# A change to a kernel

A Trainium2 kernel in Tile for eight cores. Each change is traced through the code before it is run; then its result is given, and at the end why.

## The inputs

From the reference program:

~~~python
kernel_name = 'mk_macaron_d1_jaxref_r8_1f7e15'
_drawn_inputs = setup_float32
def setup_float32(seed: int=0):
    np.random.seed(seed)
    _w = jnp.asarray
    def _L0_attn_setup():
        import jax, jax.numpy as jnp
        import numpy as np
        from math import log2, floor
        HEADS = 16
        DIM_HEAD = 64
        SCALE = DIM_HEAD ** (-0.5)
        def _get_slopes(heads):
            def pow2_slopes(n):
                start = 2 ** (-2 ** (-(log2(n) - 3)))
                return [start * start ** i for i in range(n)]
            if log2(heads).is_integer():
                return pow2_slopes(heads)
            c = 2 ** floor(log2(heads))
            return pow2_slopes(c) + pow2_slopes(2 * c)[0::2][:heads - c]
        key = jax.random.key(0)
        k1, k2, k3 = jax.random.split(key, 3)
        b, n, dim = (2, 256, 128)
        inner = HEADS * DIM_HEAD
        x = jax.random.normal(k1, (b, n, dim), dtype=jnp.float32)
        w_qkv = jax.random.normal(k2, (dim, 3 * inner), dtype=jnp.float32) * dim ** (-0.5)
        w_out = jax.random.normal(k3, (inner, dim), dtype=jnp.float32) * inner ** (-0.5)
        b_out = jnp.zeros((dim,), dtype=jnp.float32)
        return {'x': x, 'w_qkv': w_qkv, 'w_out': w_out, 'b_out': b_out}
    _L0_attn_in = _L0_attn_setup()
    def _L0_ffn_setup():
        import jax, jax.numpy as jnp
        import numpy as np
        import math
        BETA = 0.9
        THRESHOLD = 1.0
        NUM_STEPS = 5
        ALPHA = 2.0
        @jax.custom_vjp
        def spike_fn(u):
            return (u > 0).astype(u.dtype)
        def _spike_fwd(u):
            return (spike_fn(u), u)
        def _spike_bwd(u, g):
            s = jnp.pi / 2.0 * ALPHA * u
            return (g * (ALPHA / 2.0) / (1.0 + s * s),)
        spike_fn.defvjp(_spike_fwd, _spike_bwd)
        key = jax.random.key(0)
        k1, k2, k3 = jax.random.split(key, 3)
        n_embd = 128
        x = jax.random.normal(k1, (4, 256, n_embd), dtype=jnp.float32)
        W_fc = jax.random.normal(k2, (4 * n_embd, n_embd), dtype=jnp.float32) / math.sqrt(n_embd)
        W_proj = jax.random.normal(k3, (n_embd, 4 * n_embd), dtype=jnp.float32) / math.sqrt(4 * n_embd)
        return {'x': x, 'W_fc': W_fc, 'W_proj': W_proj}
    _L0_ffn_in = _L0_ffn_setup()
    _d = {'L0_attn_x': _L0_attn_in['x'], 'L0_attn_w_qkv': _L0_attn_in['w_qkv'], 'L0_attn_w_out': _L0_attn_in['w_out'], 'L0_attn_b_out': _L0_attn_in['b_out'], 'L0_ffn_W_fc': _L0_ffn_in['W_fc'], 'L0_ffn_W_proj': _L0_ffn_in['W_proj']}
    _x0 = _d['L0_attn_x']
    _d['L0_attn_x'] = jax.random.normal(jax.random.fold_in(jax.random.key(0), 1), (16, 512, 128), dtype=_x0.dtype)
    del _x0
    return _d
def setup_float32(seed=0):
    import zlib
    import numpy as np
    out = dict(_drawn_inputs(seed))
    spreads = {'L0_attn_b_out': (0.0, 0.1)}
    factors = {}
    for name, (base, spread) in spreads.items():
        noise = np.random.default_rng([zlib.crc32(name.encode()), seed]).standard_normal(out[name].shape)
        drawn = base * np.exp(spread * noise) if base else spread * noise
        out[name] = jnp.asarray(drawn.astype(out[name].dtype))
    for name, factor in factors.items():
        out[name] = (out[name] * factor).astype(out[name].dtype)
    return out
def setup_inputs():
    return {k: jnp.asarray(v).astype(jnp.bfloat16) for k, v in setup_float32(0).items()}
~~~

## The kernel

This version passes the check below.

~~~python
import math
import numpy as np
import ml_dtypes
import concourse.bass as bass
import concourse.tile as tile
from concourse import mybir
BF = mybir.dt.bfloat16
F32 = mybir.dt.float32
OP = mybir.AluOpType
ACTF = mybir.ActivationFunctionType
NCORES = 8
H = 16
DH = 64
D = 128
NTOK = 512
EPS = 1e-5
VW = 66
HV = 4
def input_shard_spec():
    return {"L0_attn_x": (("core_a", "core_b", "hbm"), None, None)}
def _slopes():
    start = 2.0 ** (-(2.0 ** -(math.log2(H) - 3)))
    return [start * start**i for i in range(H)]
def _spikes(y):
    mem, cnt, reset = 0.0, 0, 0.0
    for _ in range(5):
        reset = 1.0 if mem > 1.0 else 0.0
        mem = 0.9 * mem + y - reset
        cnt += 1 if mem > 1.0 else 0
    return cnt
def _lif_thresholds():
    ts = []
    for k in range(1, 6):
        lo, hi = 0.0, 3.0
        for _ in range(80):
            mid = 0.5 * (lo + hi)
            if _spikes(mid) >= k:
                hi = mid
            else:
                lo = mid
        ts.append(hi)
    return ts
def _alibi_weights():
    sl = np.array(_slopes())
    w = np.zeros((128, 4, H))
    jl = np.arange(128)[:, None]
    for jb in range(4):
        w[:, jb, :HV] = np.exp(sl[None, :HV] * (jl - 127) + 40.0)
        w[:, jb, HV:] = np.exp(sl[None, HV:] * (jb * 128 + jl - 511) + 40.0)
    return w
def kernel(tc, ins, outs):
    nc = tc.nc
    x, wqkv, wout = ins["L0_attn_x"], ins["L0_attn_w_qkv"], ins["L0_attn_w_out"]
    bout, wfc, wproj = ins["L0_attn_b_out"], ins["L0_ffn_W_fc"], ins["L0_ffn_W_proj"]
    out = outs[0]
    thr = _lif_thresholds()
    sl = _slopes()
    aw = _alibi_weights()
    ident_d = nc.inline_tensor(np.eye(128).astype(ml_dtypes.bfloat16), name="ident_c")
    aw_d = nc.inline_tensor(aw.reshape(128, 64).astype(np.float32), name="alibi_c")
    dec = np.zeros((128, 3, HV, VW))
    for d in range(3):
        for h in range(HV):
            dec[:, d, h, :] = np.exp(-128.0 * (d + 1) * sl[h])
    dec_d = nc.inline_tensor(dec.reshape(128, -1).astype(ml_dtypes.bfloat16), name="decay_c")
    with (
        tc.sbuf_pool(name="const", bufs=1) as cp,
        tc.sbuf_pool(name="big", bufs=1) as bp,
        tc.sbuf_pool(name="work", bufs=2) as wp,
        tc.sbuf_pool(name="pp", bufs=3) as ppool,
        tc.psum_pool(name="ps_s", bufs=2) as ps_s,
        tc.psum_pool(name="ps_o", bufs=2) as ps_o,
        tc.psum_pool(name="ps_m", bufs=2) as ps_m,
    ):
        xs = bp.tile([128, 2, 4, D], BF, name="xs")
        for b in range(2):
            nc.sync.dma_start(out=xs[:, b], in_=x[b].rearrange("(k p) d -> p k d", p=128))
        ident = cp.tile([128, 128], BF, name="ident")
        nc.scalar.dma_start(out=ident[:], in_=ident_d[:, :])
        wfc_s = cp.tile([128, 4, D], BF, name="wfc_s")
        nc.scalar.dma_start(out=wfc_s[:], in_=wfc.rearrange("(k p) d -> p k d", p=128))
        wpj_s = cp.tile([128, 512], BF, name="wpj_s")
        nc.scalar.dma_start(out=wpj_s[:], in_=wproj[:, :])
        wqkv_s = cp.tile([128, 3072], BF, name="wqkv_s")
        for i in range(3):
            nc.sync.dma_start(out=wqkv_s[:, i * 1024:(i + 1) * 1024], in_=wqkv[:, i * 1024:(i + 1) * 1024])
        alibi = cp.tile([128, 4, H], F32, name="alibi")
        nc.scalar.dma_start(out=alibi[:].rearrange("p a b -> p (a b)"), in_=aw_d[:, :])
        decay = cp.tile([128, 3, HV, VW], BF, name="decay")
        nc.scalar.dma_start(out=decay[:].rearrange("p a b c -> p (a b c)"), in_=dec_d[:, :])
        wout_s = cp.tile([128, 8, D], BF, name="wout_s")
        nc.sync.dma_start(out=wout_s[:], in_=wout.rearrange("(k p) d -> p k d", p=128))
        bias = cp.tile([128, D], BF, name="bias")
        nc.scalar.dma_start(out=bias[:], in_=bout[:].unsqueeze(0).broadcast_to([128, D]))
        mhalf = cp.tile([128, 2], F32, name="mhalf")
        nc.gpsimd.memset(mhalf[:], -0.5)
        wfcT = cp.tile([128, 4, 128], BF, name="wfcT")
        wpjT = cp.tile([128, 4, 128], BF, name="wpjT")
        for src, dst in ((wfc_s, wfcT), (wpj_s, wpjT)):
            pt = ps_m.tile([128, 4, 128], BF, name="mm")
            for k in range(4):
                sv = src[:, k] if src is wfc_s else src[:, k * 128:(k + 1) * 128]
                nc.tensor.transpose(pt[:, k], sv, ident[:])
            nc.vector.tensor_copy(out=dst[:], in_=pt[:])
        QT = [bp.tile([128, 8, NTOK], BF, name=f"QT{b}") for b in range(2)]
        KT = [bp.tile([128, 8, NTOK], BF, name=f"KT{b}") for b in range(2)]
        VA = [bp.tile([128, 4, H, VW], BF, name=f"VA{b}") for b in range(2)]
        VX = [[bp.tile([128, 3 - jb, HV, VW], BF, name=f"VX{b}_{jb}") for jb in range(3)] for b in range(2)]
        for b in range(2):
            nc.gpsimd.tensor_copy(out=VA[b][:, :, :, 64:65], in_=alibi[:].unsqueeze(3))
            nc.gpsimd.memset(VA[b][:, :, :, 65:66], 1.0)
        x1 = [bp.tile([128, 2, D], F32, name=f"x1_{u}") for u in range(4)]
        x2 = [bp.tile([128, 2, D], F32, name=f"x2_{u}") for u in range(4)]
        mine = bp.tile([128, 2, 4, D], BF, name="mine")
        every = bp.tile([128, 8, 2 * 4 * D], BF, name="every")
        def ln_T(u, src, tag):
            st = wp.tile([128, 2, 6], F32, name="st")
            mv = wp.tile([128, 2, 2], F32, name="mv")
            rs = wp.tile([128, 2], F32, name="rs")
            ve = wp.tile([128, 2], F32, name="ve")
            xn = wp.tile([128, 2, D], BF, name="xn")
            for k in range(2):
                nc.vector.bn_stats(out=st[:, k], in_=src[:, k])
                nc.vector.bn_aggr(out=mv[:, k], in_=st[:, k])
            nc.vector.tensor_scalar(out=ve[:], in0=mv[:, :, 1], scalar1=EPS, scalar2=None, op0=OP.add)
            nc.gpsimd.tensor_tensor(out=rs[:], in0=ve[:], in1=mhalf[:], op=OP.pow)
            for k in range(2):
                nc.vector.tensor_scalar(out=xn[:, k], in0=src[:, k], scalar1=mv[:, k, 0:1], scalar2=rs[:, k:k + 1],
                                        op0=OP.subtract, op1=OP.mult)
            pt = ps_m.tile([128, 2, 128], BF, name="mm")
            for k in range(2):
                nc.tensor.transpose(pt[:, k], xn[:, k], ident[:])
            xT = wp.tile([128, 256], BF, name="xT")
            nc.vector.tensor_copy(out=xT[:], in_=pt[:].rearrange("p a b -> p (a b)"))
            return xT
        def ffn(xT, resid, dst):
            hT = wp.tile([128, 4, 256], BF, name="hT")
            for g in range(2):
                hp = ps_m.tile([128, 2, 256], F32, name="mm")
                for k in range(2):
                    nc.tensor.matmul(hp[:, k], wfcT[:, 2 * g + k], xT[:], start=True, stop=True)
                hr = wp.tile([128, 2, 256], F32, name="hr")
                nc.scalar.activation(out=hr[:], in_=hp[:], func=ACTF.Relu)
                nc.vector.tensor_tensor(out=hT[:, 2 * g:2 * g + 2], in0=hr[:], in1=hp[:], op=OP.mult)
            yp = ps_m.tile([128, 2, D], F32, name="mm")
            for k in range(2):
                for f in range(4):
                    nc.tensor.matmul(yp[:, k], hT[:, f, k * 128:(k + 1) * 128], wpjT[:, f], start=f == 0, stop=f == 3)
            acc = wp.tile([128, 2, D], BF, name="acc")
            nc.vector.tensor_scalar(out=acc[:], in0=yp[:], scalar1=thr[0], scalar2=None, op0=OP.is_gt)
            for t in thr[1:]:
                nc.vector.scalar_tensor_tensor(out=acc[:], in0=yp[:], scalar=t, in1=acc[:], op0=OP.is_gt, op1=OP.add)
            nc.vector.scalar_tensor_tensor(out=dst, in0=acc[:], scalar=0.1, in1=resid, op0=OP.mult, op1=OP.add)
        def stage_a(u):
            b, half = u // 2, u % 2
            t0 = half * 256
            xu = xs[:, b, 2 * half:2 * half + 2]
            ffn(ln_T(u, xu, "a"), xu, x1[u][:])
            xT = ln_T(u, x1[u][:], "b")
            for g in range(4):
                for w0, dst in ((0, QT[b]), (1024, KT[b])):
                    pq = ps_m.tile([128, 2, 256], F32, name="mm")
                    for k in range(2):
                        p = 2 * g + k
                        nc.tensor.matmul(pq[:, k], wqkv_s[:, w0 + p * 128:w0 + (p + 1) * 128], xT[:], start=True, stop=True)
                    if w0 == 0:
                        nc.scalar.copy(out=dst[:, 2 * g:2 * g + 2, t0:t0 + 256], in_=pq[:])
                    else:
                        nc.vector.tensor_copy(out=dst[:, 2 * g:2 * g + 2, t0:t0 + 256], in_=pq[:])
            for k in range(2):
                jb = 2 * half + k
                for g in range(2):
                    pv = ps_m.tile([128, 8, DH], F32, name="mm")
                    nc.tensor.matmul(pv[:].rearrange("p a b -> p (a b)"), xT[:, k * 128:(k + 1) * 128],
                                     wqkv_s[:, 2048 + g * 512:2048 + (g + 1) * 512], start=True, stop=True)
                    nc.vector.tensor_tensor(out=VA[b][:, jb, 8 * g:8 * g + 8, 0:64], in0=pv[:],
                                            in1=alibi[:, jb, 8 * g:8 * g + 8].unsqueeze(2).broadcast_to([128, 8, DH]), op=OP.mult)
                for d in range(3 - jb):
                    nc.vector.tensor_tensor(out=VX[b][jb][:, d], in0=VA[b][:, jb, 0:HV, :], in1=decay[:, d], op=OP.mult)
        O = [bp.tile([128, 2, H, DH], BF, name=f"O{u}") for u in range(4)]
        def s_pair(u, p):
            b, half = u // 2, u % 2
            if half == 0:
                groups = [[(0, 0, 0, 256), (1, 256, 128, 256)]]
            else:
                groups = [[(3, 0, 384, 512), (0, 128, 256, 512)], [(2, 0, 256, 512), (1, 256, 256, 512)]]
            res = []
            for gi, grp in enumerate(groups):
                n = sum(i1 - i0 for _, _, i0, i1 in grp)
                sp = ps_s.tile([128, 2, 512], F32, name="S")
                for jb, c, i0, i1 in grp:
                    for e in range(2):
                        nc.tensor.matmul(sp[:, e, c:c + i1 - i0], KT[b][64 * e:64 * e + 64, p, jb * 128:(jb + 1) * 128],
                                         QT[b][64 * e:64 * e + 64, p, i0:i1], start=True, stop=True)
                pt = ppool.tile([128, 2, 512], BF, name=f"P{gi}")
                nc.scalar.activation(out=pt[:, :, 0:n], in_=sp[:, :, 0:n], func=ACTF.Exp, scale=DH ** -0.5)
                diags = [0, 256] if half == 0 else [0]
                for c in diags:
                    nc.gpsimd.affine_select(out=pt[:, :, c:c + 128], in_=pt[:, :, c:c + 128], pattern=[[0, 2], [1, 128]],
                                            compare_op=OP.is_ge, fill=0.0, base=0, channel_multiplier=-1)
                res.append(pt)
            return res
        def pcol(half, jb, ib):
            if half == 0:
                return (0, {(0, 0): 0, (0, 1): 128, (1, 1): 256}[(jb, ib)])
            return {(3, 3): (0, 0), (0, 2): (0, 128), (0, 3): (0, 256), (2, 2): (1, 0), (2, 3): (1, 128),
                    (1, 2): (1, 256), (1, 3): (1, 384)}[(jb, ib)]
        def av_pair(u, p, pts):
            b, half = u // 2, u % 2
            op = ps_o.tile([128, 2, 2, VW], F32, name="Op")
            for k in range(2):
                ib = 2 * half + k
                for e in range(2):
                    h = 2 * p + e
                    for jb in range(ib + 1):
                        gi, c = pcol(half, jb, ib)
                        d = ib - jb
                        rhs = VA[b][:, jb, h] if (h >= HV or d == 0) else VX[b][jb][:, d - 1, h]
                        nc.tensor.matmul(op[:, k, e], pts[gi][:, e, c:c + 128], rhs, start=jb == 0, stop=jb == ib)
            rc = wp.tile([128, 2, 2, 2], F32, name="rc")
            nc.vector.reciprocal(out=rc[:], in_=op[:, :, :, 64:66])
            nc.vector.tensor_tensor(out=O[u][:, :, 2 * p:2 * p + 2], in0=op[:, :, :, 0:64],
                                    in1=rc[:, :, :, 0:1].broadcast_to([128, 2, 2, DH]), op=OP.mult)
        def stage_b(u):
            prev = None
            for p in range(8):
                cur = s_pair(u, p)
                if prev is not None:
                    av_pair(u, p - 1, prev)
                prev = cur
            av_pair(u, 7, prev)
        def stage_c(u):
            b, half = u // 2, u % 2
            OT = wp.tile([128, 8, 256], BF, name="OT")
            for g in range(2):
                pt = ps_m.tile([128, 4, 2, 128], BF, name="mm")
                for q in range(4):
                    for k in range(2):
                        p = 4 * g + q
                        nc.tensor.transpose(pt[:, q, k], O[u][:, k, 2 * p:2 * p + 2].rearrange("p a b -> p (a b)"), ident[:])
                nc.vector.tensor_copy(out=OT[:, 4 * g:4 * g + 4], in_=pt[:].rearrange("p a b c -> p a (b c)"))
            xb = wp.tile([128, 2, D], F32, name="xb")
            nc.gpsimd.tensor_tensor(out=xb[:], in0=x1[u][:], in1=bias[:].unsqueeze(1).broadcast_to([128, 2, D]), op=OP.add)
            zp = ps_m.tile([128, 2, D], F32, name="mm")
            for k in range(2):
                for p in range(8):
                    nc.tensor.matmul(zp[:, k], OT[:, p, k * 128:(k + 1) * 128], wout_s[:, p], start=p == 0, stop=p == 7)
            nc.vector.tensor_tensor(out=x2[u][:], in0=zp[:], in1=xb[:], op=OP.add)
            ffn(ln_T(u, x2[u][:], "c"), x2[u][:], mine[:, b, 2 * half:2 * half + 2])
        stage_a(0)
        stage_a(1)
        stage_b(0)
        stage_a(2)
        stage_b(1)
        stage_c(0)
        stage_a(3)
        stage_b(2)
        stage_c(1)
        stage_b(3)
        stage_c(2)
        stage_c(3)
        from concourse.kernels.custom_comms.mesh import tile_mesh_allgather_device
        tile_mesh_allgather_device(tc, every[:], mine[:].rearrange("p a b c -> p (a b c)"), "R p f -> S p R f",
                                   replica_groups=[list(range(8))])
        for r in range(8):
            eng = nc.sync if r % 2 == 0 else nc.scalar
            eng.dma_start(out=out[2 * r:2 * r + 2].rearrange("b (k p) d -> p b k d", p=128),
                          in_=every[:, r].rearrange("p (b k d) -> p b k d", b=2, k=4))
~~~

## The check

Each version is built for the chip and then run in the instruction-level simulator with its race detector on. The run must end, and the outputs must be finite and agree with the reference within bounds. A version can fail by a data race, a semaphore race, a deadlock, NaN or inf, wrong values, a read of memory that it has not written, or a refusal by the build. The simulator fills memory that was never written with NaN and refuses most reads of bytes that still belong to an earlier tile. Tile gives a tile its slot at its first write; tiles of one tag take their slots in the order in which the code first writes them, while other ready work may be reordered; a deadlock over slots is found when the kernel is built.

## Change 1, to the kernel above

~~~diff
--- before.py
+++ after.py
@@ -63,57 +63,66 @@
         for h in range(HV):
             dec[:, d, h, :] = np.exp(-128.0 * (d + 1) * sl[h])
     dec_d = nc.inline_tensor(dec.reshape(128, -1).astype(ml_dtypes.bfloat16), name="decay_c")
+    pid_groups = [list(range(NCORES))]
+    units = [(0, 0), (0, 1), (1, 1), (1, 0)]
     with (
         tc.sbuf_pool(name="const", bufs=1) as cp,
         tc.sbuf_pool(name="big", bufs=1) as bp,
-        tc.sbuf_pool(name="work", bufs=2) as wp,
-        tc.sbuf_pool(name="pp", bufs=3) as ppool,
+        tc.sbuf_pool(name="work", bufs=4) as wp,
+        tc.sbuf_pool(name="pp", bufs=4) as ppool,
         tc.psum_pool(name="ps_s", bufs=2) as ps_s,
         tc.psum_pool(name="ps_o", bufs=2) as ps_o,
         tc.psum_pool(name="ps_m", bufs=2) as ps_m,
     ):
-        xs = bp.tile([128, 2, 4, D], BF, name="xs")
+        xs = bp.tile([128, 2, 2, 2, D], BF, name="xs")
+        ident = cp.tile([128, 128], BF, name="ident")
+        wfc_s = cp.tile([128, 4, D], BF, name="wfc_s")
+        wpj_s = cp.tile([128, 512], BF, name="wpj_s")
+        wqkv_s = cp.tile([128, 3072], BF, name="wqkv_s")
+        alibi = cp.tile([128, 4, H], F32, name="alibi")
+        decay = cp.tile([128, 3, HV, VW], BF, name="decay")
+        wout_s = cp.tile([128, 8, D], BF, name="wout_s")
+        bias = cp.tile([128, D], BF, name="bias")
+        bias10 = cp.tile([128, D], F32, name="bias10")
+        mhalf = cp.tile([128, 2], F32, name="mhalf")
         for b in range(2):
-            nc.sync.dma_start(out=xs[:, b], in_=x[b].rearrange("(k p) d -> p k d", p=128))
-        ident = cp.tile([128, 128], BF, name="ident")
+            nc.sync.dma_start(out=xs[:, b], in_=x[b].rearrange("(h p k) d -> p h k d", p=128, k=2))
+        nc.scalar.dma_start(out=wfc_s[:], in_=wfc.rearrange("(k p) d -> p k d", p=128))
         nc.scalar.dma_start(out=ident[:], in_=ident_d[:, :])
-        wfc_s = cp.tile([128, 4, D], BF, name="wfc_s")
-        nc.scalar.dma_start(out=wfc_s[:], in_=wfc.rearrange("(k p) d -> p k d", p=128))
-        wpj_s = cp.tile([128, 512], BF, name="wpj_s")
         nc.scalar.dma_start(out=wpj_s[:], in_=wproj[:, :])
-        wqkv_s = cp.tile([128, 3072], BF, name="wqkv_s")
         for i in range(3):
             nc.sync.dma_start(out=wqkv_s[:, i * 1024:(i + 1) * 1024], in_=wqkv[:, i * 1024:(i + 1) * 1024])
-        alibi = cp.tile([128, 4, H], F32, name="alibi")
-        nc.scalar.dma_start(out=alibi[:].rearrange("p a b -> p (a b)"), in_=aw_d[:, :])
-        decay = cp.tile([128, 3, HV, VW], BF, name="decay")
-        nc.scalar.dma_start(out=decay[:].rearrange("p a b c -> p (a b c)"), in_=dec_d[:, :])
-        wout_s = cp.tile([128, 8, D], BF, name="wout_s")
+        nc.sync.dma_start(out=alibi[:].rearrange("p a b -> p (a b)"), in_=aw_d[:, :])
+        nc.sync.dma_start(out=decay[:].rearrange("p a b c -> p (a b c)"), in_=dec_d[:, :])
         nc.sync.dma_start(out=wout_s[:], in_=wout.rearrange("(k p) d -> p k d", p=128))
-        bias = cp.tile([128, D], BF, name="bias")
-        nc.scalar.dma_start(out=bias[:], in_=bout[:].unsqueeze(0).broadcast_to([128, D]))
-        mhalf = cp.tile([128, 2], F32, name="mhalf")
+        nc.sync.dma_start(out=bias[:], in_=bout[:].unsqueeze(0).broadcast_to([128, D]))
         nc.gpsimd.memset(mhalf[:], -0.5)
+        rot = {"n": 0, "pools": [ps_m, ps_s, ps_m, ps_o, ps_m, ps_s, ps_m, ps_o]}
+        tags = {id(ps_m): "mm", id(ps_s): "S", id(ps_o): "Op"}
+        def mm_tile(shape, dt):
+            pool = rot["pools"][rot["n"] % len(rot["pools"])]
+            rot["n"] += 1
+            return pool.tile(shape, dt, name=tags[id(pool)])
         wfcT = cp.tile([128, 4, 128], BF, name="wfcT")
         wpjT = cp.tile([128, 4, 128], BF, name="wpjT")
-        for src, dst in ((wfc_s, wfcT), (wpj_s, wpjT)):
-            pt = ps_m.tile([128, 4, 128], BF, name="mm")
+        def prep_w(src, dst):
+            pt = mm_tile([128, 4, 128], BF)
             for k in range(4):
                 sv = src[:, k] if src is wfc_s else src[:, k * 128:(k + 1) * 128]
                 nc.tensor.transpose(pt[:, k], sv, ident[:])
-            nc.vector.tensor_copy(out=dst[:], in_=pt[:])
+            nc.scalar.copy(out=dst[:], in_=pt[:])
         QT = [bp.tile([128, 8, NTOK], BF, name=f"QT{b}") for b in range(2)]
         KT = [bp.tile([128, 8, NTOK], BF, name=f"KT{b}") for b in range(2)]
         VA = [bp.tile([128, 4, H, VW], BF, name=f"VA{b}") for b in range(2)]
         VX = [[bp.tile([128, 3 - jb, HV, VW], BF, name=f"VX{b}_{jb}") for jb in range(3)] for b in range(2)]
-        for b in range(2):
-            nc.gpsimd.tensor_copy(out=VA[b][:, :, :, 64:65], in_=alibi[:].unsqueeze(3))
-            nc.gpsimd.memset(VA[b][:, :, :, 65:66], 1.0)
-        x1 = [bp.tile([128, 2, D], F32, name=f"x1_{u}") for u in range(4)]
-        x2 = [bp.tile([128, 2, D], F32, name=f"x2_{u}") for u in range(4)]
-        mine = bp.tile([128, 2, 4, D], BF, name="mine")
-        every = bp.tile([128, 8, 2 * 4 * D], BF, name="every")
-        def ln_T(u, src, tag):
+        x0 = {u: bp.tile([128, 2, D], F32, name=f"x0_{u[0]}{u[1]}") for u in units}
+        x1 = {u: bp.tile([128, 2, D], F32, name=f"x1_{u[0]}{u[1]}") for u in units}
+        x1b = {u: bp.tile([128, 2, D], F32, name=f"x1b_{u[0]}{u[1]}") for u in units}
+        x2 = {u: bp.tile([128, 2, D], F32, name=f"x2_{u[0]}{u[1]}") for u in units}
+        mine = {u: bp.tile([128, 2, D], BF, name=f"mine{u[0]}{u[1]}") for u in units}
+        every = {u: bp.tile([128, 8, 2 * D], BF, name=f"every{u[0]}{u[1]}") for u in units}
+        O = {u: bp.tile([128, 2, H, DH], BF, name=f"O{u[0]}{u[1]}") for u in units}
+        def ln_T(src, eps, eng, natural):
             st = wp.tile([128, 2, 6], F32, name="st")
             mv = wp.tile([128, 2, 2], F32, name="mv")
             rs = wp.tile([128, 2], F32, name="rs")
@@ -121,65 +130,75 @@
             xn = wp.tile([128, 2, D], BF, name="xn")
             for k in range(2):
                 nc.vector.bn_stats(out=st[:, k], in_=src[:, k])
+            for k in range(2):
                 nc.vector.bn_aggr(out=mv[:, k], in_=st[:, k])
-            nc.vector.tensor_scalar(out=ve[:], in0=mv[:, :, 1], scalar1=EPS, scalar2=None, op0=OP.add)
+            nc.vector.tensor_scalar(out=ve[:], in0=mv[:, :, 1], scalar1=eps, scalar2=None, op0=OP.add)
             nc.gpsimd.tensor_tensor(out=rs[:], in0=ve[:], in1=mhalf[:], op=OP.pow)
-            for k in range(2):
-                nc.vector.tensor_scalar(out=xn[:, k], in0=src[:, k], scalar1=mv[:, k, 0:1], scalar2=rs[:, k:k + 1],
-                                        op0=OP.subtract, op1=OP.mult)
-            pt = ps_m.tile([128, 2, 128], BF, name="mm")
+            yield
+            for k in range(2):
+                eng.tensor_scalar(out=xn[:, k], in0=src[:, k], scalar1=mv[:, k, 0:1], scalar2=rs[:, k:k + 1],
+                                  op0=OP.subtract, op1=OP.mult)
+            pt = mm_tile([128, 2, 128], BF)
             for k in range(2):
                 nc.tensor.transpose(pt[:, k], xn[:, k], ident[:])
             xT = wp.tile([128, 256], BF, name="xT")
-            nc.vector.tensor_copy(out=xT[:], in_=pt[:].rearrange("p a b -> p (a b)"))
+            if natural:
+                nc.vector.tensor_copy(out=xT[:].rearrange("d (p k) -> d k p", k=2), in_=pt[:])
+            else:
+                nc.vector.tensor_copy(out=xT[:], in_=pt[:].rearrange("p a b -> p (a b)"))
+            yield
             return xT
         def ffn(xT, resid, dst):
             hT = wp.tile([128, 4, 256], BF, name="hT")
             for g in range(2):
-                hp = ps_m.tile([128, 2, 256], F32, name="mm")
+                hp = mm_tile([128, 2, 256], F32)
                 for k in range(2):
                     nc.tensor.matmul(hp[:, k], wfcT[:, 2 * g + k], xT[:], start=True, stop=True)
-                hr = wp.tile([128, 2, 256], F32, name="hr")
+                hr = wp.tile([128, 2, 256], BF, name="hr")
                 nc.scalar.activation(out=hr[:], in_=hp[:], func=ACTF.Relu)
-                nc.vector.tensor_tensor(out=hT[:, 2 * g:2 * g + 2], in0=hr[:], in1=hp[:], op=OP.mult)
-            yp = ps_m.tile([128, 2, D], F32, name="mm")
+                nc.vector.tensor_tensor(out=hT[:, 2 * g:2 * g + 2], in0=hr[:], in1=hr[:], op=OP.mult)
+                yield
+            yp = mm_tile([128, 2, D], F32)
             for k in range(2):
                 for f in range(4):
                     nc.tensor.matmul(yp[:, k], hT[:, f, k * 128:(k + 1) * 128], wpjT[:, f], start=f == 0, stop=f == 3)
-            acc = wp.tile([128, 2, D], BF, name="acc")
-            nc.vector.tensor_scalar(out=acc[:], in0=yp[:], scalar1=thr[0], scalar2=None, op0=OP.is_gt)
-            for t in thr[1:]:
-                nc.vector.scalar_tensor_tensor(out=acc[:], in0=yp[:], scalar=t, in1=acc[:], op0=OP.is_gt, op1=OP.add)
-            nc.vector.scalar_tensor_tensor(out=dst, in0=acc[:], scalar=0.1, in1=resid, op0=OP.mult, op1=OP.add)
-        def stage_a(u):
-            b, half = u // 2, u % 2
+            for i, t in enumerate(thr):
+                nc.vector.scalar_tensor_tensor(out=dst, in0=yp[:], scalar=t, in1=resid if i == 0 else dst,
+                                               op0=OP.is_gt, op1=OP.add)
+            yield
+        def stage_a(u, eng):
+            b, half = u
             t0 = half * 256
-            xu = xs[:, b, 2 * half:2 * half + 2]
-            ffn(ln_T(u, xu, "a"), xu, x1[u][:])
-            xT = ln_T(u, x1[u][:], "b")
-            for g in range(4):
-                for w0, dst in ((0, QT[b]), (1024, KT[b])):
-                    pq = ps_m.tile([128, 2, 256], F32, name="mm")
-                    for k in range(2):
-                        p = 2 * g + k
-                        nc.tensor.matmul(pq[:, k], wqkv_s[:, w0 + p * 128:w0 + (p + 1) * 128], xT[:], start=True, stop=True)
-                    if w0 == 0:
-                        nc.scalar.copy(out=dst[:, 2 * g:2 * g + 2, t0:t0 + 256], in_=pq[:])
-                    else:
-                        nc.vector.tensor_copy(out=dst[:, 2 * g:2 * g + 2, t0:t0 + 256], in_=pq[:])
-            for k in range(2):
+            xu = xs[:, b, half]
+            nc.gpsimd.tensor_scalar(out=x0[u][:], in0=xu, scalar1=10.0, scalar2=None, op0=OP.mult)
+            xT = yield from ln_T(xu, EPS, eng, False)
+            yield from ffn(xT, x0[u][:], x1[u][:])
+            xT = yield from ln_T(x1[u][:], 100.0 * EPS, eng, True)
+            nc.gpsimd.tensor_tensor(out=x1b[u][:], in0=x1[u][:], in1=bias10[:].unsqueeze(1).broadcast_to([128, 2, D]), op=OP.add)
+            def vpart(k):
                 jb = 2 * half + k
                 for g in range(2):
-                    pv = ps_m.tile([128, 8, DH], F32, name="mm")
+                    pv = mm_tile([128, 8, DH], F32)
                     nc.tensor.matmul(pv[:].rearrange("p a b -> p (a b)"), xT[:, k * 128:(k + 1) * 128],
                                      wqkv_s[:, 2048 + g * 512:2048 + (g + 1) * 512], start=True, stop=True)
                     nc.vector.tensor_tensor(out=VA[b][:, jb, 8 * g:8 * g + 8, 0:64], in0=pv[:],
                                             in1=alibi[:, jb, 8 * g:8 * g + 8].unsqueeze(2).broadcast_to([128, 8, DH]), op=OP.mult)
-                for d in range(3 - jb):
-                    nc.vector.tensor_tensor(out=VX[b][jb][:, d], in0=VA[b][:, jb, 0:HV, :], in1=decay[:, d], op=OP.mult)
-        O = [bp.tile([128, 2, H, DH], BF, name=f"O{u}") for u in range(4)]
+                    if g == 0:
+                        for d in range(3 - jb):
+                            nc.gpsimd.tensor_tensor(out=VX[b][jb][:, d], in0=VA[b][:, jb, 0:HV, :], in1=decay[:, d], op=OP.mult)
+            for g in range(4):
+                for w0, dst in ((0, QT[b]), (1024, KT[b])):
+                    pq = mm_tile([128, 2, 256], F32)
+                    for k in range(2):
+                        p = 2 * g + k
+                        nc.tensor.matmul(pq[:, k], wqkv_s[:, w0 + p * 128:w0 + (p + 1) * 128], xT[:], start=True, stop=True)
+                    nc.any.tensor_copy(out=dst[:, 2 * g:2 * g + 2, t0:t0 + 256], in_=pq[:])
+                yield
+                if g < 2:
+                    vpart(g)
+                    yield
         def s_pair(u, p):
-            b, half = u // 2, u % 2
+            b, half = u
             if half == 0:
                 groups = [[(0, 0, 0, 256), (1, 256, 128, 256)]]
             else:
@@ -206,7 +225,7 @@
             return {(3, 3): (0, 0), (0, 2): (0, 128), (0, 3): (0, 256), (2, 2): (1, 0), (2, 3): (1, 128),
                     (1, 2): (1, 256), (1, 3): (1, 384)}[(jb, ib)]
         def av_pair(u, p, pts):
-            b, half = u // 2, u % 2
+            b, half = u
             op = ps_o.tile([128, 2, 2, VW], F32, name="Op")
             for k in range(2):
                 ib = 2 * half + k
@@ -221,48 +240,78 @@
             nc.vector.reciprocal(out=rc[:], in_=op[:, :, :, 64:66])
             nc.vector.tensor_tensor(out=O[u][:, :, 2 * p:2 * p + 2], in0=op[:, :, :, 0:64],
                                     in1=rc[:, :, :, 0:1].broadcast_to([128, 2, 2, DH]), op=OP.mult)
-        def stage_b(u):
+        def stage_c(u, eng):
+            OT = wp.tile([128, 8, 256], BF, name="OT")
+            zp = None
+            for g in range(2):
+                pt = mm_tile([128, 4, 2, 128], BF)
+                for q in range(4):
+                    for k in range(2):
+                        p = 4 * g + q
+                        nc.tensor.transpose(pt[:, q, k], O[u][:, k, 2 * p:2 * p + 2].rearrange("p a b -> p (a b)"), ident[:])
+                nc.any.tensor_copy(out=OT[:, 4 * g:4 * g + 4], in_=pt[:].rearrange("p a b c -> p a (b c)"))
+                yield
+            zp = mm_tile([128, 2, D], F32)
+            for k in range(2):
+                for p in range(8):
+                    nc.tensor.matmul(zp[:, k], OT[:, p].rearrange("c (t k) -> c k t", k=2)[:, k], wout_s[:, p],
+                                     start=p == 0, stop=p == 7)
+            nc.vector.scalar_tensor_tensor(out=x2[u][:], in0=zp[:], scalar=10.0, in1=x1b[u][:], op0=OP.mult, op1=OP.add)
+            yield
+            xT = yield from ln_T(x2[u][:], 100.0 * EPS, eng, False)
+            acc = wp.tile([128, 2, D], F32, name="acc")
+            yield from ffn(xT, x2[u][:], acc[:])
+            nc.scalar.mul(out=mine[u][:], in_=acc[:], mul=0.1)
+            b, half = u
+            with tc.collective(replica_groups=pid_groups, shared_outs=[every[u][:]], sems=1) as cc:
+                (recv,) = cc.sems
+                cc.remote_dma_broadcast_einops(every[u][:], mine[u][:].rearrange("p k d -> p (k d)"), remote_sem=recv,
+                                               repeat="R p f -> S p R f")
+                cc.wait_inc(recv, 16, acquire=[every[u][:]])
+            for g in range(2):
+                nc.sync.dma_start(
+                    out=out.rearrange("(r b) (h p k) d -> b h p r (k d)", b=2, h=2, k=2)[b, half][:, 4 * g:4 * g + 4],
+                    in_=every[u][:, 4 * g:4 * g + 4])
+            yield
+        def drain(gen):
+            for _ in gen:
+                pass
+        def chain(*gens):
+            for g in gens:
+                yield from g
+        def step(gen, n):
+            for _ in range(n):
+                next(gen, None)
+        def stage_b(u, filler, per):
             prev = None
             for p in range(8):
                 cur = s_pair(u, p)
+                step(filler, per)
                 if prev is not None:
                     av_pair(u, p - 1, prev)
                 prev = cur
             av_pair(u, 7, prev)
-        def stage_c(u):
-            b, half = u // 2, u % 2
-            OT = wp.tile([128, 8, 256], BF, name="OT")
-            for g in range(2):
-                pt = ps_m.tile([128, 4, 2, 128], BF, name="mm")
-                for q in range(4):
-                    for k in range(2):
-                        p = 4 * g + q
-                        nc.tensor.transpose(pt[:, q, k], O[u][:, k, 2 * p:2 * p + 2].rearrange("p a b -> p (a b)"), ident[:])
-                nc.vector.tensor_copy(out=OT[:, 4 * g:4 * g + 4], in_=pt[:].rearrange("p a b c -> p a (b c)"))
-            xb = wp.tile([128, 2, D], F32, name="xb")
-            nc.gpsimd.tensor_tensor(out=xb[:], in0=x1[u][:], in1=bias[:].unsqueeze(1).broadcast_to([128, 2, D]), op=OP.add)
-            zp = ps_m.tile([128, 2, D], F32, name="mm")
-            for k in range(2):
-                for p in range(8):
-                    nc.tensor.matmul(zp[:, k], OT[:, p, k * 128:(k + 1) * 128], wout_s[:, p], start=p == 0, stop=p == 7)
-            nc.vector.tensor_tensor(out=x2[u][:], in0=zp[:], in1=xb[:], op=OP.add)
-            ffn(ln_T(u, x2[u][:], "c"), x2[u][:], mine[:, b, 2 * half:2 * half + 2])
-        stage_a(0)
-        stage_a(1)
-        stage_b(0)
-        stage_a(2)
-        stage_b(1)
-        stage_c(0)
-        stage_a(3)
-        stage_b(2)
-        stage_c(1)
-        stage_b(3)
-        stage_c(2)
-        stage_c(3)
-        from concourse.kernels.custom_comms.mesh import tile_mesh_allgather_device
-        tile_mesh_allgather_device(tc, every[:], mine[:].rearrange("p a b c -> p (a b c)"), "R p f -> S p R f",
-                                   replica_groups=[list(range(8))])
-        for r in range(8):
-            eng = nc.sync if r % 2 == 0 else nc.scalar
-            eng.dma_start(out=out[2 * r:2 * r + 2].rearrange("b (k p) d -> p b k d", p=128),
-                          in_=every[:, r].rearrange("p (b k d) -> p b k d", b=2, k=4))
+        prep_w(wfc_s, wfcT)
+        prep_w(wpj_s, wpjT)
+        nc.gpsimd.tensor_scalar(out=bias10[:], in0=bias[:], scalar1=10.0, scalar2=None, op0=OP.mult)
+        a0, a1 = stage_a(units[0], nc.vector), stage_a(units[1], nc.vector)
+        done = object()
+        while next(a0, done) is not done:
+            next(a1, None)
+        for b in range(2):
+            nc.gpsimd.tensor_copy(out=VA[b][:, :, :, 64:65], in_=alibi[:].unsqueeze(3))
+            nc.gpsimd.memset(VA[b][:, :, :, 65:66], 1.0)
+        rot["pools"] = [ps_m]
+        stage_b(units[0], a1, 2)
+        drain(a1)
+        f = chain(stage_a((1, 0), nc.gpsimd), stage_a((1, 1), nc.gpsimd))
+        stage_b(units[1], f, 4)
+        drain(f)
+        f = chain(stage_c(units[0], nc.vector), stage_c(units[1], nc.vector))
+        stage_b(units[2], f, 3)
+        drain(f)
+        f = stage_c(units[2], nc.vector)
+        stage_b(units[3], f, 1)
+        drain(f)
+        rot["pools"] = [ps_m, ps_s, ps_m, ps_o]
+        drain(stage_c(units[3], nc.vector))
~~~

### Trace

1. The diff, hunk by hunk.
 - Setup: `units` is new, `work` goes to 4 buffers and `pp` to 4. `xs` becomes [128,2,2,2,D] with token = half·256 + 2p + k. `bias10` is added and the loads change queues.
 - `mm_tile` rotates PSUM tiles over tags `mm`, `S` and `Op`, and `prep_w` evacuates on ScalarE.
 - The initialisation of `VA` columns 64 and 65 leaves its early place. `x0`, `x1b` and per-unit `mine` and `every` are added, and `O` moves up.
 - `ln_T` and `ffn` become generators, the residual is scaled by 10, and `hr` is bf16.
 - `stage_a`: new `x0`, `x1b` and `vpart`. `VX` products move to GpSimd.
 - `stage_c`: strided `OT` operand, `x2` from `x1b`, and one collective and two stores per unit.
 - Driver: a0 and a1 are interleaved, then the `VA` columns are written, then stages b and c run with fillers.

2. SBUF space. `const` is about 15 KB. `big` is 2048 + 32768 + 16896 + 6336 + 16384 + 2048 + 16384 + 16384 = 109248 bytes. `work` is about 9.4 KB × 4, and `pp` is 2 × 2048 × 4 = 16384. The total is near 180 KB against the 208 KiB that the Trainium skill's SBUF page gives as usable, so the space fits with a wide margin.

3. PSUM space. Tag `S` is 4096 bytes, two banks, times 2 buffers = 4 banks. `Op` takes 2 banks, since its largest tile is now `[128,2,256]` F32 = 2048 bytes. `mm` takes 2. The sum is 8 of 8. `[128,4,2,128]` BF is 2048 bytes and `[128,8,DH]` F32 is 2048 bytes, so no rotated tile exceeds its slot.

4. Can the rotated slots deadlock? Every `mm_tile` is allocated, filled and evacuated before the next `yield`. In `ffn`, `hp` is read by the Relu before `yield`, and `yp` by the five threshold instructions before `yield`. During `stage_b` the line `rot["pools"] = [ps_m]` keeps fillers off `S` and `Op`. No PSUM tile is held over a yield while another generator needs its slot. For `work`, the interleave keeps at most two units' `xT`, `hT` and statistics alive against 4 buffers, so no cycle appears.

5. Scaled arithmetic. `x0` = 10x. Each threshold adds 1 through `op0=OP.is_gt, op1=OP.add`, so `x1` is ten times the old value, which had 0.1 per spike. Variance is 100 times larger, and `100.0 * EPS` matches. `x2` = 10·z + 10·x1 + 10·bias, and `mul=0.1` restores the scale. `bias10` is written by `nc.gpsimd.tensor_scalar(out=bias10[:]...` before a0 first advances, ahead of the read in `x1b`. The algebra agrees.

6. Token order. `xs` puts token 2p+k at (p,k). After the transpose, `xT[:].rearrange("d (p k) -> d k p", k=2)` writes column 2p+k, so Q, K and V see natural order. `OT[:, p].rearrange("c (t k) -> c k t", k=2)[:, k]` takes columns 2t+k, which returns to the layout of `x1b`. The store uses `(h p k)` as well. The permutations cancel.

7. Operands. `eng.tensor_scalar` on GpSimd reads `src`, `mv` and `rs`, all in SBUF. The `VX` product reads `VA` and `decay`, also in SBUF. `nc.any.tensor_copy` reads PSUM, but engine choice keeps such copies off GpSimd. `scalar_tensor_tensor` has one PSUM tensor, `yp` or `zp`. The PSUM page of the Trainium skill bars GpSimd from PSUM and a second PSUM tensor on VectorE; neither occurs.

8. Who writes `VA[b][:, :, :, 64:66]` before its first read? In `vpart(k)` the write is `out=VA[b][:, jb, 8 * g:8 * g + 8, 0:64]`, columns 0 to 63 only. With g == 0 the next line is `nc.gpsimd.tensor_tensor(out=VX[b][jb][:, d], in0=VA[b][:, jb, 0:HV, :], in1=decay[:, d], op=OP.mult)`, which reads all 66 columns. The only writers of columns 64 and 65 are the `nc.gpsimd.tensor_copy(... 64:65 ...)` and the `memset(... 65:66 ...)` in the driver.

9. Order in the driver, by hand. `while next(a0, done) is not done: next(a1, None)` comes first. a0 is unit (0,0). Its yields are 2 in `ln_T`, 3 in `ffn`, 2 in `ln_T`, then in the g loop 2 at g=0, 2 at g=1, 1 at g=2 and 1 at g=3: 13 in all. `vpart(0)` is traced while producing yield 9, with jb=0 and d=0,1,2. `vpart(1)` comes with yield 11, jb=1 and d=0,1. That is five GpSimd products reading `VA[0]` columns 64 and 65. a1, unit (0,1), is advanced 13 times too, so its `vpart(0)` with jb=2 and d=0 is a sixth. Only after the loop ends does `for b in range(2):` write the columns.

10. Could the scheduler lift the later writes above the reads? Dependencies follow the traced order: the product reads `VA[0]` columns 64:66 first, and the later copy and memset write them, a write after a read. The tracker holds the writes behind the reads, so no legal schedule heals the order. The reads also meet no earlier tile's contents, since `VA0` sits in a `bufs=1` pool under its own name. Its bytes there are simply never written.

11. Consequence. The simulator holds NaN there, so `VX[0][0]`, `VX[0][1]` and `VX[0][2]` get NaN in columns 64 and 65. In `av_pair((0,0), 0, ...)` with ib=1, jb=0, h=0, d=1, the operand is `VX[0][0][:, 0, 0]`, and `op[:, 1, 0, 64]`, the softmax denominator, becomes NaN. The reciprocal spreads it to `O`. The origin is the unwritten read. For b=1 the columns are written before `stage_a((1,0))` runs, so that batch is sound.

12. Remaining places. Each unit's collective has its own `every[u]` and `recv`, with `cc.wait_inc(recv, 16, acquire=[every[u][:]])` before the stores. The internals of that helper are not printed. The bf16 `hr` squares a rounded value and could move spikes near a threshold. Both lie far behind step 9 in time.

13. Forecast. The first fault met should be the read of `VA[0]` columns 64 and 65 by the `VX` products inside the a0/a1 loop, certain on every schedule. Its visible mark is NaN, so a report as NaN is the near alternative. The cause is memory read before it is written, and it precedes any output.

Verdict before the run: it reads memory that it has not written, or goes out of bounds (chance of passing: 3 in 100).

### Result

The version read memory that it had not written, or went out of bounds.

~~~text
concourse.bass_interp.WorkerFailure: Worker process crashed during simulation: 1 (exit code 1), 2 (exit code 1), 3 (exit code 1), 4 (exit code 1), 5 (exit code 1), 6 (exit code 1), 7 (exit code 1), 8 (exit code 1)
Worker 1 raised RuntimeError: Attempt to read data for sbuf tensor VA0_145 (id: 23) accessed memory that's partially uninitialized
(The other workers' errors are in this exception's `raised`, and on stderr.)
~~~

## Trying a fix

Steps 8 and 9 found this fault: worker 1's message names `VA0_145`, the tile `VA0`, as partially uninitialized, matching columns 64 and 65, which the `VX` products read. Both column writes must be traced before either stage generator advances; elsewhere the order already holds.

~~~diff
--- before.py
+++ after.py
@@ -295,11 +295,11 @@
         prep_w(wpj_s, wpjT)
         nc.gpsimd.tensor_scalar(out=bias10[:], in0=bias[:], scalar1=10.0, scalar2=None, op0=OP.mult)
+        for b in range(2):
+            nc.gpsimd.tensor_copy(out=VA[b][:, :, :, 64:65], in_=alibi[:].unsqueeze(3))
+            nc.gpsimd.memset(VA[b][:, :, :, 65:66], 1.0)
         a0, a1 = stage_a(units[0], nc.vector), stage_a(units[1], nc.vector)
         done = object()
         while next(a0, done) is not done:
             next(a1, None)
-        for b in range(2):
-            nc.gpsimd.tensor_copy(out=VA[b][:, :, :, 64:65], in_=alibi[:].unsqueeze(3))
-            nc.gpsimd.memset(VA[b][:, :, :, 65:66], 1.0)
         rot["pools"] = [ps_m]
         stage_b(units[0], a1, 2)
~~~

With the copy and memset traced first, all six products of the loop read written columns and wait for those writes. The move adds no tile and no PSUM use; the copy needs only `alibi`, already loaded. What remains is what the first fault hid: the four hand-written collectives, whose helper is not printed, and the bf16 square that may flip spikes. These weigh moderately against a pass. Chance of passing: 80 in 100.

The patched version passed the check.

The run confirms that the initialised columns let the whole kernel pass, though not on a chip, where the patched version was not run. The patch cures the fault and gives up only the later place of the two writers. "Both column writes must be traced before either stage generator advances" asks too much: those of `VA[0]` need only precede the first `VX` product, traced on the way to a0's yield 9, and those of `VA[1]` were already in time where the change had put them.

## Why change 1 failed

The deciding rule comes from the check's description: a version can fail by a read of memory that it has not written, and bytes that a later instruction will write do not count. Before the change, the `for b in range(2):` block stood ahead of every `stage_a` call and protected these reads.

A chip could give wrong values too, by the code. Column 64 of `VX[0]` would hold whatever values lay in `VA[0]` times `decay`. Nothing rewrites it, and `av_pair` uses it in the softmax denominator. The version was not run on a chip.

The trace in hindsight. The forecast named the right fault and the right verdict. Steps 8 and 9 decided it: the 13 yields, `vpart(0)` at yield 9, `vpart(1)` at yield 11 and the six early products all recount correctly. So does the space sum of 109248 bytes.

Step 13 is false in "Its visible mark is NaN": the run stopped with a RuntimeError at the read. Step 11's "get NaN" for `VX[0]` and "becomes NaN" for the denominator were not reached, for the same reason.

Step 12 left two doubts, the bf16 `hr` and the unprinted inside of the collective. Its "Both lie far behind step 9 in time" is false for `hr`: a0's first `ffn` writes and squares `hr` before the `xT` that its `vpart` uses exists, so that rounding comes ahead of the early products. Only the collective comes later. The patched version keeps both, so in the simulator neither fails. The same pass supports steps 4 to 7 on slots, scaling, token order and operands.

To carry over. When one-off initialisation of part of a tile is moved in a driver built from generators, count the yields to find which consumers are issued before it, and compare the columns each writer covers with the full slice the consumers read.
